# A change to a kernel

A Trainium2 kernel in raw Bass for eight cores. Each change is traced through the code before it is run; then its result is given, and at the end why.

## The inputs

From the reference program:

~~~python
kernel_name = 'mk_prb_d1_jaxref_1024_1ae2ae'
def setup_inputs(seed: int = 0):
    np.random.seed(seed)
    _w = jnp.asarray
    def _L0_attn_setup():
        import jax, jax.numpy as jnp
        import numpy as np
        D_MODEL = 1024
        NUM_HEADS = 16
        D_K = D_MODEL // NUM_HEADS
        key = jax.random.key(seed)
        ks = jax.random.split(key, 9)
        B, S = (2, 2048)
        s = 1.0 / np.sqrt(D_MODEL)
        x = jax.random.normal(ks[0], (B, S, D_MODEL), dtype=jnp.float32)
        wq = jax.random.normal(ks[1], (D_MODEL, D_MODEL), dtype=jnp.float32) * s
        wk = jax.random.normal(ks[2], (D_MODEL, D_MODEL), dtype=jnp.float32) * s
        wv = jax.random.normal(ks[3], (D_MODEL, D_MODEL), dtype=jnp.float32) * s
        wo = jax.random.normal(ks[4], (D_MODEL, D_MODEL), dtype=jnp.float32) * s
        bq = jax.random.normal(ks[5], (D_MODEL,), dtype=jnp.float32) * 0.01
        bk = jax.random.normal(ks[6], (D_MODEL,), dtype=jnp.float32) * 0.01
        bv = jax.random.normal(ks[7], (D_MODEL,), dtype=jnp.float32) * 0.01
        bo = jax.random.normal(ks[8], (D_MODEL,), dtype=jnp.float32) * 0.01
        return {'x': x, 'wq': wq, 'bq': bq, 'wk': wk, 'bk': bk, 'wv': wv, 'bv': bv, 'wo': wo, 'bo': bo}
    _L0_attn_in = _L0_attn_setup()
    def _L0_ffn_setup():
        import jax, jax.numpy as jnp
        import numpy as np
        CAPACITY_FACTOR = 0.5
        key = jax.random.key(seed)
        ks = jax.random.split(key, 5)
        B, S, D, F = (4, 4096, 1024, 4096)
        scale_in = 1.0 / np.sqrt(D)
        scale_ff = 1.0 / np.sqrt(F)
        return {'hidden_states': jax.random.normal(ks[0], (B, S, D), dtype=jnp.float32), 'w_router': jax.random.normal(ks[1], (D,), dtype=jnp.float32) * scale_in, 'W1': jax.random.normal(ks[2], (D, F), dtype=jnp.float32) * scale_in, 'b1': jnp.zeros((F,), dtype=jnp.float32), 'W2': jax.random.normal(ks[3], (F, D), dtype=jnp.float32) * scale_ff, 'b2': jnp.zeros((D,), dtype=jnp.float32)}
    _L0_ffn_in = _L0_ffn_setup()
    _d = {
        "L0_attn_x": _L0_attn_in["x"],
        "L0_attn_wq": _L0_attn_in["wq"],
        "L0_attn_bq": _L0_attn_in["bq"],
        "L0_attn_wk": _L0_attn_in["wk"],
        "L0_attn_bk": _L0_attn_in["bk"],
        "L0_attn_wv": _L0_attn_in["wv"],
        "L0_attn_bv": _L0_attn_in["bv"],
        "L0_attn_wo": _L0_attn_in["wo"],
        "L0_attn_bo": _L0_attn_in["bo"],
        "L0_ffn_w_router": _L0_ffn_in["w_router"],
        "L0_ffn_W1": _L0_ffn_in["W1"],
        "L0_ffn_b1": _L0_ffn_in["b1"],
        "L0_ffn_W2": _L0_ffn_in["W2"],
        "L0_ffn_b2": _L0_ffn_in["b2"],
    }
    _x0 = _d["L0_attn_x"]
    _d["L0_attn_x"] = jax.random.normal(jax.random.fold_in(jax.random.key(seed), 1), (32, 2048, 1024), dtype=_x0.dtype)
    del _x0
    return _d
~~~

## The kernel

This version passes the check below. Parts that the changes do not touch are left out, as marked.

~~~python
import contextlib
import numpy as np
import ml_dtypes
import concourse.bass as bass
from concourse.bass import IndirectOffsetOnAxis as IOA
import concourse.mybir as mybir
from concourse.bass_utils import run_bass_kernel_spmd
F32 = mybir.dt.float32
BF16 = mybir.dt.bfloat16
U32 = mybir.dt.uint32
AF = mybir.ActivationFunctionType
ALU = mybir.AluOpType
# ... lines 13 to 18 left out
    def up(self, event=None, n=1):
        self.count += n
        if event is not None:
            self.values[self.name, event] = self.count
        return self.handle, n
    def at(self, event):
        if self.counting:
            return self.handle, 1
        return self.handle, self.values[self.name, event]
    def name_now(self, event):
        self.values[self.name, event] = self.count
    def now(self):
        return self.handle, self.count
PAIRS = 8
CHUNKS = 4
STEPS = 8
ROWSTEPS = PAIRS * CHUNKS * STEPS
W1SLOTS = 8
TOKSLOTS = 3
WQSLOTS = 4
RING = 4
COST = {"q": 8, "k": 8, "v": 8, "o": 8, "f1": 8, "f2": 8, "ot": 2, "gt": 2, "xt": 2, "fl": 0, "p7": 1, "o7": 1}
def row_projections(r, p):
    return [(w, r, p, n) for w in ("q", "k", "v") for n in range(4)]
def first_projections(r):
    units = [("xt", r, t) for t in range(8)]
    for n in range(4):
        units += [("q", r, 0, n), ("k", r, 0, n), ("v", r, 0, n)]
# ... lines 47 to 52 stand in the diff
    for i, mt in enumerate(tiles):
        if i + 1 < len(tiles):
            units.append(("ot", r, tiles[i + 1]))
        units += [("o", r, mt, 0), ("o", r, mt, 1)]
    return units
def feed_forward(r, ahead):
    head = ahead[-4:]
    units = ahead[:-4]
    for m in range(4):
        units += head[m:m + 1] + [("gt", r, m)]
    for ch in range(2):
        units += [("f1", r, ch, f) for f in range(32)]
        units += [("fl", r, ch, 0), ("fl", r, ch, 1)]
        if ch == 0:
            units += [("gt", r, m) for m in range(4, 7)]
        for s in range(8):
            units += [("f2", r, ch, s, i) for i in range(4)]
            if ch == 0 and s == 0:
                units.append(("gt", r, 7))
    return units
class Plan:
    def __init__(self, R):
# ... lines 75 to 83 stand in the diff
            self.step[u] = self.N
        self.order = self.before + [u for f in self.fill for u in f] + self.after
# ... lines 86 to 96 stand in the diff
            return self.first_ffn(r) if unit[2] < 4 else 0
        if kind == "fl" and unit[3] == 1:
            return self.step[("fl", r, unit[2], 0)] + 1
        if kind == "f2":
            return self.step[("f1", r, unit[2], 31)] + 2
        return 0
    def rows_stored(self, r, mt):
        if r == self.R - 1 and mt >= 8:
            return r * ROWSTEPS + 192 + 8 * (mt // 4 + 1)
        return r * ROWSTEPS + 224 + 8 * (mt // 4 + 1)
    def place_row(self, r):
# ... lines 108 to 119 left out
        for l in range(ROWSTEPS):
# ... lines 121 to 124 left out
            while True:
# ... lines 126 to 140 left out
                if cost > 0 and credit < cost / 2 and not (queue is part and l % 32 >= 28) and l < ROWSTEPS - 1:
                    break
                unit = queue.pop(0)
                self.fill[g].append(unit)
                self.step[unit] = g
                credit -= cost
                left -= cost
        assert not stream and not any(quota)
    def banks(self):
# ... lines 150 to 156 stand in the diff
            else:
                self.turn[u] = len(self.turns)
                self.turns.append(u)
        self.token_tiles = [u for u in self.order if u[0] in ("ot", "gt", "xt")]
        self.token_index = {u: n for n, u in enumerate(self.token_tiles)}
# ... lines 162 to 168 stand in the diff
        pool = [[] for _ in range(N + 1)]
        vec = [[] for _ in range(N + 1)]
        act = [[] for _ in range(N + 1)]
        def put(plan, s, *task):
            plan[min(max(s, 0), N)].append(task)
        for n, u in enumerate(self.token_tiles):
            if n < 16:
                continue
            s = step[self.token_tiles[n - TOKSLOTS]]
            if u[0] == "ot":
                put(sp, max(s, self.rows_stored(u[1], u[2]) + 1), "tok", n)
            elif u[0] == "xt":
                put(sp, max(s, self.ln_step(u[1], u[2]) + 5), "tok", n)
            else:
                put(pool, max(s, self.rank_step(u[1], 15) + 6), "gather", n)
        for r in range(R):
# ... lines 185 to 191 stand in the diff
                for s8 in range(8):
                    i = (2 * r + ch) * 8 + s8
                    s = step[self.f2_unit(i - 2)] if i >= 2 else 78 + i
                    put(sp, s, "w2", i)
            put(sp, step[("f1", r, 1, 31)], "wo", r)
        for n in range(R * PAIRS * 3):
            if n >= WQSLOTS:
                put(sp, step[self.wq_units(n - WQSLOTS)], "wq", n)
            if n % 3 == 2 and n >= 6:
                put(sp, step[self.wq_units(n - 6)], "bv", n // 3)
        for g in range(0, N - 2 * STEPS, STEPS):
            put(sp, g + STEPS, "ostage", g // STEPS)
        for r in range(R):
# ... lines 205 to 209 left out
            if r + 1 < R:
                for t in range(16):
                    a = self.ln_step(r + 1, t)
                    put(sp, a - 4, "x", r + 1, t)
                    put(vec, a, "stats", r + 1, t)
                    put(pool, a, "pow", r + 1, t)
                    put(vec, a + 1, "norm", r + 1, t)
                    put(vec, a + 2, "xn", r + 1, t)
                    put(pool, a + 3, "base", r + 1, t)
                    put(sp, a + 3, "xnst", r + 1, t)
                    put(sp, a + 4, "basest", r + 1, t)
                a = self.ln_step(r + 1, 15)
                put(act, a + 3, "gate", r + 1)
# ... lines 223 to 229 stand in the diff
            k1 = self.rank_step(r, 15)
            put(sp, k1 + 2, "combld", r)
            put(vec, k1 + 5, "index", r)
            for ch in range(2):
                g = step[("f2", r, ch, 7, 3)]
                for i in range(4):
# ... lines 236 to 247 stand in the diff
            put(pool, step[self.wq_units(n - WQSLOTS)] - 10, "cvwq", n)
        for n in range(4):
            put(pool, 140 + 4 * n, "cvwq", n)
# ... lines 251 to 253 left out
        rank = {"pow": 0, "gather": 1, "scatter": 1, "oadd": 2, "oadd7": 3, "comb": 3, "cvw1": 4, "cvwq": 4, "cvw2": 4, "cvwo": 4, "base": 5,
                "tok": 0, "w1": 1, "w2": 1, "wq": 1, "bv": 1, "wo": 1, "bo": 1, "x": 2, "ostage": 3, "scst": 2, "scld": 2, "combld": 2, "xnst": 4, "basest": 4}
        for tasks in sp + pool:
            tasks.sort(key=lambda t: rank[t[0]])
        self.sp, self.pool, self.vec, self.act = sp, pool, vec, act
    def f1_unit(self, i):
        return ("f1", i // 64, i // 32 % 2, i % 32)
    def f2_unit(self, i):
        return ("f2", i // 16, i // 8 % 2, i % 8, 3)
    def wq_units(self, n):
        return (("q", "k", "v")[n % 3], n // 24, n // 3 % 8, 3)
def build_program(S, D, F, R):
    values = {}
    plan = Plan(R)
    _write_program(S, D, F, R, plan, values, True)
    return _write_program(S, D, F, R, plan, values, False)
def _write_program(S, D, F, R, plan, values, counting):
    ST = S // 128
    DT = D // 128
    FT = F // 128
    SEL = S // 2
    NMS = SEL // 128
    N = plan.N
# ... lines 277 to 279 left out
        return nc.dram_tensor(name, shape, dt, kind="ExternalInput").ap()
    def scratch(name, shape, dt):
        return nc.dram_tensor(name, shape, dt, kind="Internal").ap()
# ... lines 283 to 295 left out
    id_h = din("ident", [128, 128], BF16)
    lt_h = din("lower", [128, 128])
    tok_h = din("tokens", [128, ST])
# ... lines 299 to 305 left out
    combd = scratch("combd", [S, 2], F32)
    out_rows = out_hbm.rearrange("r s d -> (r s) d")
    def signal(name):
# ... lines 309 to 315 stand in the diff
    BASE0, XN0 = signals("BASE0", 2), signal("XN0")
    TOK, GATH = signals("TOK", TOKSLOTS), signals("GATH", TOKSLOTS)
    WQ0, WQL, BVL = signals("WQ0", WQSLOTS), signals("WQL", WQSLOTS), signals("BVL", 2)
    W1L, W2L = signals("W1L", W1SLOTS), signals("W2L", 2)
    WOL, BOL = signal("WOL"), signal("BOL")
    OSTG = signals("OSTG", 2)
    OADD, OADD7, SCAT = signals("OADD", 2), signal("OADD7"), signals("SCAT", 4)
    SCST, SCLD, COMBW, COMBR = signal("SCST"), signal("SCLD"), signal("COMBW"), signal("COMBR")
    FILL, SCORE, VALUE, END = signal("FILL"), signal("SCORE"), signal("VALUE"), signal("END")
    ACT, VEC, POOL = signal("ACT"), signal("VEC"), signal("POOL")
    def sb(name, shape, dt=F32):
        return est.enter_context(nc.sbuf_tensor(name, shape, dt))
    bq_sb, bk_sb, b1_sb = sb("bq_sb", [128, DT]), sb("bk_sb", [128, DT]), sb("b1_sb", [128, FT])
    hb1 = sb("hb1", [128, FT])
    b2_sb, wr_sb = sb("b2_sb", [128, D]), sb("wr_sb", [128, D])
# ... lines 331 to 341 stand in the diff
    rka, rkb, rkc = sb("rka", [128, ST]), sb("rkb", [128, ST]), sb("rkc", [128, ST])
    rk_u = sb("rk_u", [128, ST], U32)
    comb_sb = sb("comb_sb", [128, ST, 2])
    comb2 = sb("comb2", [128, 2, NMS, 2])
    idxu = sb("idxu", [128, 2, NMS], U32)
    rec = sb("rec", [128, 2, 4])
    wq_sb = sb("wq_sb", [128, WQSLOTS, DT, 128], BF16)
    xn_T = sb("xn_T", [128, DT, S], BF16)
    q_sb, k_sb = sb("q_sb", [128, 2, S], BF16), sb("k_sb", [128, 2, S], BF16)
    v_sb = sb("v_sb", [128, 2, ST, 2, 66], BF16)
    attn = sb("attn", [128, 2, 2, 2, 512], BF16)
    ostg = sb("ostg", [128, 2, 4, 128], BF16)
    with nc.sbuf_tensor("xn0", [128, ST, D], BF16) as xn0:
# ... lines 355 to 359 left out
    with nc.sbuf_tensor("s16", [2 * ST, 128], F32) as s16:
        pass
    xnb = sb("xnb", [128, 2, D], BF16)
    tok = sb("tok", [128, TOKSLOTS, D], BF16)
    xng_T = sb("xng_T", [128, DT, 512], BF16)
    with nc.sbuf_tensor("x0", [128, ST, D], F32) as x0:
        pass
    with contextlib.ExitStack() as es:
        bo_sb = es.enter_context(nc.sbuf_tensor("bo_sb", [128, D], F32))
        oT = es.enter_context(nc.sbuf_tensor("oT", [128, 2, DT, 128], BF16))
# ... lines 370 to 375 left out
    ps_s = [est.enter_context(nc.psum_tensor(f"ps_s{k}", [128, 1024], F32)) for k in range(2)]
    ps_v = est.enter_context(nc.psum_tensor("ps_v", [128, 2, 512], F32))
    with contextlib.ExitStack() as es:
        ps_t = [es.enter_context(nc.psum_tensor(f"ps_t{k}", [128, DT, 128], BF16)) for k in range(2)]
    ps_f = [est.enter_context(nc.psum_tensor(f"ps_f{k}", [128, 512], F32)) for k in range(2)]
    def step_of(g):
        return g // ROWSTEPS, g // 32 % PAIRS, g // STEPS % CHUNKS, g % STEPS
    def x_tile(r, t):
        return x0[:, t, :] if r == 0 else xst[:, t % 2, :]
    def landed_x(r, t):
        return X0[t].at((r, t)) if r == 0 else XLD[t % 2].at((r, t))
    def stored_base(r, t):
        return BASE0[t // 8].at("all") if r == 0 else BASEST[t % 2].at((r, t))
    def wq_index(r, p, w):
        return (r * PAIRS + p) * 3 + w
    conversions = [("wq", n) for n in range(4, 6)]
    for tasks in plan.pool:
# ... lines 393 to 398 stand in the diff
        if q == 2:
            return [ps_v[:, 0, :], ps_v[:, 1, :]]
        return [ps_f[(len(plan.turns) + n) % 2][:, :] for n in range(2)]
    def end_tile(q):
        return (gy, gs)[q % 2][:, q // 2 * 2:q // 2 * 2 + 2, :].rearrange("p a c -> p (a c)")
    def weights_there(w):
# ... lines 405 to 411 stand in the diff
        def load_wq(n):
            eng.wait_ge(*FILL.at(plan.wq_units(n - WQSLOTS)))
            eng.wait_ge(*converted("wq", n % 24))
# ... lines 415 to 421 stand in the diff
            if kind == "tok":
                n = t[1]
                u = plan.token_tiles[n]
                eng.wait_ge(*FILL.at(plan.token_tiles[n - TOKSLOTS]))
                if u[0] == "ot":
                    eng.wait_ge(*OSTG[u[2] // 4 % 2].at(plan.rows_stored(u[1], u[2]) // STEPS - 1))
                    src = od[u[1] % 2]
                else:
                    eng.wait_ge(*XNST[u[2] % 2].at((u[1], u[2])))
                    src = xnd[u[1] % 2]
                eng.dma_start(out=tok[:, n % TOKSLOTS, :], in_=src[u[2] * 128:(u[2] + 1) * 128, :]).then_inc(*TOK[n % TOKSLOTS].up(n, 16))
            elif kind == "w1":
                i = t[1]
                f = i % 32
                if i >= W1SLOTS:
                    eng.wait_ge(*FILL.at(plan.f1_unit(i - W1SLOTS)))
                if i < W1SLOTS:
                    eng.wait_ge(*XN0.at("all"))
                elif i % 64 < W1SLOTS:
                    eng.wait_ge(*FILL.at(("o", i // 64 - 1, 15, 1)))
                eng.wait_ge(*converted("w1", f // 2))
                eng.dma_start(out=w1_sb[:, i % W1SLOTS].rearrange("p k m -> p (k m)"), in_=w1d[f]).then_inc(*W1L[i % W1SLOTS].up(i, 16))
            elif kind == "w2":
                i = t[1]
                if i >= 2:
                    eng.wait_ge(*FILL.at(plan.f2_unit(i - 2)))
                else:
                    eng.wait_ge(*BASE0[1].at("all"))
# ... lines 450 to 455 left out
            elif kind == "wo":
                r = t[1]
                eng.wait_ge(*FILL.at(("f1", r, 1, 31)))
                eng.wait_ge(*converted("wo", 0))
                eng.dma_start(out=w1_sb[:, :, :, :].rearrange("p k a b -> p (k a b)"), in_=wod).then_inc(*WOL.up(r, 16))
            elif kind == "bo":
                r = t[1]
                eng.wait_ge(*FILL.at(("f2", r, 1, 7, 3)))
                eng.dma_start(out=bo_sb[:, :], in_=bo_h).then_inc(*BOL.up(r, 16))
            elif kind == "x":
# ... lines 466 to 468 left out
                elif r > 1:
                    eng.wait_ge(*BASEST[k % 2].at((r - 1, ST - 2 + k)))
                eng.dma_start(out=xst[:, k % 2, :], in_=x_hbm[r, k * 128:(k + 1) * 128, :]).then_inc(*XLD[k % 2].up((r, k), 16))
            elif kind == "xnst":
                r, k = t[1], t[2]
                eng.wait_ge(*VEC.at(("xn", r, k)))
                if k == 0 and r > 1:
                    eng.wait_ge(*FILL.at(("gt", r - 2, NMS - 1)))
                eng.dma_start(out=xnd[r % 2][k * 128:(k + 1) * 128, :], in_=xnb[:, k % 2, :]).then_inc(*XNST[k % 2].up((r, k), 16))
                XNST[k % 2].name_now(("row", r))
            elif kind == "basest":
                r, k = t[1], t[2]
                eng.wait_ge(*POOL.at(("base", r, k)))
                if r == 0:
                    eng.dma_start(out=out_hbm[r, k * 128:(k + 1) * 128, :], in_=x0[:, k, :]).then_inc(*BASE0[k // 8].up("all", 16))
# ... lines 484 to 486 left out
            elif kind == "ostage":
                b = t[1]
                r, p, c, _ = step_of(b * STEPS)
                eng.wait_ge(*VEC.at(("norm", b)))
                if r > 1 and p == 0 and c < 2:
                    eng.wait_ge(*FILL.at(("ot", r - 2, ST - 1)))
                eng.dma_start(out=od[r % 2, c * 512:(c + 1) * 512, p * 128:(p + 1) * 128].rearrange("(q p) d -> p q d", p=128), in_=ostg[:, b % 2]).then_inc(*OSTG[b % 2].up(b, 16))
            elif kind == "scst":
# ... lines 495 to 498 left out
                eng.dma_start(out=scd[0].rearrange("(t p) -> t p", p=128), in_=s16[r % 2 * ST:(r % 2 + 1) * ST, :]).then_inc(*SCST.up(r, 16))
            elif kind == "scld":
                r = t[1]
                eng.wait_ge(*SCST.at(r))
                if r == 0:
                    eng.wait_ge(*BASE0[0].at("all"))
                else:
                    eng.wait_ge(*FILL.at(("f2", r - 1, 1, 7, 3)))
                eng.dma_start(out=sB[:, :], in_=scd[0].partition_broadcast(128)).then_inc(*SCLD.up(r, 16))
            elif kind == "combld":
                r = t[1]
                eng.wait_ge(*COMBW.at(r))
                if r > 1:
# ... lines 512 to 521 stand in the diff
        for dst, src in ((wr_sb, wr_h), (b2_sb, b2_h), (lt_sb, lt_h)):
            eng.dma_start(out=dst[:, :], in_=src).then_inc(*LATE.up("all", 16))
        eng.dma_start(out=comb_sb[:, :, 0:1], in_=tok_h.unsqueeze(2), allow_slow_non_contiguous=True).then_inc(*LATE.up("all", 16))
        load_bv(1)
        for t in range(ST):
            eng.wait_ge(*ACT.at(("xn0", t)))
            eng.dma_start(out=xnd[0][t * 128:(t + 1) * 128, :], in_=xn0[:, t, :]).then_inc(*XN0.up("all", 16))
        for g in range(N + 1):
            for t in plan.sp[g]:
                task(t)
        for sem in BASEST:
            eng.wait_ge(*sem.at(("row", R - 1)))
        for sem in SCAT:
            eng.wait_ge(*sem.at((R - 1, 1)))
        for mt in (6, 7):
            eng.wait_ge(*OADD[mt % 2].at((R - 1, mt)))
        eng.wait_ge(*OADD7.at("all"))
        for sem in BASE0:
            eng.wait_ge(*sem.at("all"))
    def pool_program(eng):
        done = [0]
        def convert(name, out, in_):
            k = done[0]
            done[0] += 1
# ... lines 546 to 554 stand in the diff
                power(t[1], t[2])
            elif kind == "base":
                r, k = t[1], t[2]
                eng.wait_ge(*VEC.at(("dot", r, k)))
                if r == 0:
                    eng.wait_ge(*ACT.at(("xn0", k)))
                eng.tensor_scalar(x_tile(r, k), x_tile(r, k), r1p[:, k:k + 1], nmr[:, k:k + 1], ALU.mult, ALU.add).then_inc(*POOL.up(("base", r, k)))
            elif kind == "gather":
                n = t[1]
                _, r, m = plan.token_tiles[n]
                eng.wait_ge(*VEC.at(("index", r)))
                eng.wait_ge(*FILL.at(plan.token_tiles[n - TOKSLOTS]))
                if r == 0:
                    eng.wait_ge(*XN0.at("all"))
# ... lines 569 to 574 left out
            elif kind == "scatter":
# ... lines 576 to 580 left out
                eng.indirect_dma_start(
                    out=out_rows, out_offset=IOA(idxu[:, r % 2, m:m + 1], 0), in_=y_sb[:, m % 4, :], in_offset=None,
                    compute_op=ALU.add, element_offset=r * S * D).then_inc(*SCAT[m % 4].up((r, m // 4), 16))
            elif kind == "oadd":
# ... lines 585 to 589 left out
                eng.dma_start(out=out_hbm[r, mt * 128:(mt + 1) * 128, :], in_=ost[:, mt % 2, :], accum_op=ALU.add).then_inc(*OADD[mt % 2].up((r, mt), 16))
            elif kind == "oadd7":
# ... lines 592 to 594 left out
                eng.dma_start(out=out_hbm[r, mt * 128:(mt + 1) * 128, :], in_=y_sb[:, mt % 4, :], accum_op=ALU.add).then_inc(*OADD7.up("all", 16))
# ... lines 596 to 605 left out
                convert(("wq", t[1]), wqkvd[t[1]], wqkv_h[t[1]])
            elif kind == "cvw2":
                convert(("w2", t[1]), w2d[t[1]], w2_h[t[1]])
            elif kind == "cvwo":
# ... lines 610 to 617 stand in the diff
        for g in range(N + 1):
            for t in plan.pool[g]:
                task(t)
        for q in range(4):
            mt = 12 + q
            eng.wait_ge(*(VEC if q % 2 == 0 else ACT).at(("end", q)))
            eng.wait_ge(*OADD[mt % 2].at((R - 1, mt)))
            eng.dma_start(out=out_hbm[R - 1, mt * 128:(mt + 1) * 128, :], in_=end_tile(q), accum_op=ALU.add).then_inc(*OADD7.up("all", 16))
    def tensor_program(eng):
# ... lines 627 to 632 stand in the diff
            kind = u[0]
            if kind == "fl":
# ... lines 635 to 641 stand in the diff
                if p == 0:
                    eng.wait_ge(*(ACT if r == 0 else VEC).at(("xnT", r, 4 * n + 3)))
                if n == 0:
                    eng.wait_ge(*weights_there(w))
                for k in range(DT):
                    mm = eng.matmul(bank[:, :], wq_sb[:, w % WQSLOTS, k, :], xn_T[:, k, n * 512:(n + 1) * 512], start=(k == 0), stop=(k == DT - 1))
            elif kind == "v":
                _, r, p, n = u
# ... lines 650 to 658 left out
            elif kind in ("xt", "ot", "gt"):
                n = plan.token_index[u]
                if n < 16:
                    eng.wait_ge(*ACT.at(("xn0", n)))
                    src = xn0[:, n, :]
                else:
                    eng.wait_ge(*(GATH if kind == "gt" else TOK)[n % TOKSLOTS].at(n))
                    src = tok[:, n % TOKSLOTS, :]
# ... lines 667 to 669 left out
            elif kind == "p7":
                _, r, c = u
                b = (r * PAIRS + PAIRS - 1) * CHUNKS + c
                eng.wait_ge(*VEC.at(("norm", b)))
                tb = ps_t[plan.turn[u] % 2]
                for q in range(8):
                    mm = eng.transpose(tb[:, q, :], ostg[:, b % 2, q % 4, :], id_sb[:, :])
            elif kind == "o7":
                _, r, mt, n = u
                if mt % 4 == 0 and n == 0:
                    eng.wait_ge(*VEC.at(("oT7", r, mt // 4)))
                mm = eng.matmul(bank[:, :], oT[:, mt // 4 % 2, mt % 4, :], wo_sb[:, DT - 1, n * 512:(n + 1) * 512], start=True, stop=True)
            elif kind == "o":
# ... lines 683 to 689 stand in the diff
            elif kind == "f1":
                _, r, ch, f = u
                i = (2 * r + ch) * 32 + f
                if f == 0:
                    eng.wait_ge(*VEC.at(("xngT", r, 4 * ch + 3)))
                eng.wait_ge(*W1L[i % W1SLOTS].at(i))
                for k in range(DT):
                    mm = eng.matmul(bank[:, :], w1_sb[:, i % W1SLOTS, k, :], xng_T[:, k, :], start=(k == 0), stop=(k == DT - 1))
            else:
                _, r, ch, s, i = u
# ... lines 700 to 704 left out
                for f in range(FT):
                    mm = eng.matmul(bank[:, i * 128:(i + 1) * 128], h_sb[:, f, i * 128:(i + 1) * 128], w2_sb[:, n % 2, f, :], start=(f == 0), stop=(f == FT - 1))
            mm.then_inc(*FILL.up(u))
# ... lines 708 to 714 stand in the diff
                    eng.wait_ge(*ACT.at(("exp", g - 1, i)))
                for par in range(2):
                    mm = eng.matmul(ps_s[i][:, par * 512:(par + 1) * 512], k_sb[64 * par:64 * par + 64, p % 2, kt * 128:(kt + 1) * 128],
                                    q_sb[64 * par:64 * par + 64, p % 2, c * 512:(c + 1) * 512], start=True, stop=True)
                mm.then_inc(*SCORE.up((g, i)))
        def value(g):
# ... lines 721 to 727 stand in the diff
                kt = 2 * j + i
                eng.wait_ge(*ACT.at(("exp", g, i)))
                for par in range(2):
                    for q in range(4):
                        mm = eng.matmul(ps_v[:, par, q * 65:(q + 1) * 65], attn[:, g % 2, i, par, q * 128:(q + 1) * 128], v_sb[:, p % 2, kt, par, 0:65],
# ... lines 733 to 739 stand in the diff
        for g in range(N):
            if g + 1 < N:
                score(g + 1)
            for u in plan.fill[g]:
                unit(u)
            value(g)
        for u in plan.after:
            unit(u)
        eng.wait_ge(*VEC.at(("oT7", R - 1, 3)))
# ... lines 749 to 754 left out
    def scalar_program(eng):
        def exps(g):
            for i in range(2):
                eng.activation(attn[:, g % 2, i].rearrange("p a q -> p (a q)"), ps_s[i][:, :], AF.Exp, scale=0.125)._wait_ge(*SCORE.at((g, i))).then_inc(*ACT.up(("exp", g, i)))
        def square(r, ch, f):
# ... lines 760 to 764 left out
            eng.activation(gs[:, i, :], gy[:, i, :], AF.Square)._wait_ge(*VEC.at(("y", r, ch, f))).then_inc(*ACT.up(("square", r, ch, f)))
        def tanh(r, ch, f):
            i = f % RING
            eng.activation(gs[:, i, :], gs[:, i, :], AF.Tanh, scale=8.0 * GA * GB)._wait_ge(*VEC.at(("z", r, ch, f))).then_inc(*ACT.up(("tanh", r, ch, f)))
# ... lines 769 to 773 left out
        def unit(u):
            if u[0] == "f1":
                gelu(u[1], u[2], u[3])
# ... lines 777 to 789 stand in the diff
                exps(g + 1)
            for u in plan.fill[g]:
                unit(u)
            for kind, r in plan.act[g]:
                eng.activation(gth[:, :], sc[:, r % 2, :], AF.Tanh, scale=0.5)._wait_ge(*VEC.at(("score", r))).then_inc(*ACT.up(("gate", r)))
        eng.activation(end_tile(1), ps_s[1][:, :], AF.Identity)._wait_ge(*END.at(1)).then_inc(*ACT.up(("end", 1)))
        eng.wait_ge(*END.at(3))
        for n in range(2):
            eng.activation(end_tile(3)[:, n * 512:(n + 1) * 512], end_bank(3)[n], AF.Identity).then_inc(*ACT.up(("end", 3)))
    def empty0(eng, t):
        turn = plan.turn["xt", 0, t]
        eng.activation(xn_T[:, :, t * 128:(t + 1) * 128], ps_t[turn % 2][:, :, :], AF.Identity)._wait_ge(*FILL.at(("xt", 0, t))).then_inc(*ACT.up(("out of bank", turn)))
        ACT.name_now(("xnT", 0, t))
    def vector_program(eng):
        def v(inst, event=None):
# ... lines 805 to 833 stand in the diff
                eng.wait_ge(*SCST.at(r - 1))
            if t >= 2:
                eng.wait_ge(*XNST[t % 2].at((r, t - 2)))
            elif r > 1:
                eng.wait_ge(*XNST[t % 2].at((r - 1, ST - 2 + t)))
            dot(r, t)
        def normed(r, t):
# ... lines 841 to 846 stand in the diff
                v(eng.transpose(s16[:, 32 * b:32 * b + 32], sc[32 * b:32 * b + 32, :, :].rearrange("p a t -> p (a t)")), ("turned", r))
        def rank(r, t):
            own = sc[:, r % 2, t:t + 1]
            c = slice(t, t + 1)
            if t == 0:
                eng.wait_ge(*ACT.at(("gate", r)))
                if r > 0:
                    eng.wait_ge(*COMBW.at(r - 1))
                v(eng.tensor_scalar(comb_sb[:, :, 1:2], gth[:, :].unsqueeze(2), 0.5, 0.5, ALU.mult, ALU.add))
# ... lines 856 to 861 left out
        def index(r):
            eng.wait_ge(*COMBR.at(r))
            v(eng.tensor_copy(idxu[:, r % 2, :], comb2[:, r % 2, :, 0:1].rearrange("p k c -> p (k c)")), ("index", r))
        def gated(r, m):
            v(eng.tensor_single_scalar(y_sb[:, m % 4, :], y_sb[:, m % 4, :], comb2[:, r % 2, m, 1:2], ALU.mult), ("gated", r, m))
        def hidden(r, ch, f):
            i = f % RING
            eng.wait_ge(*ACT.at(("tanh", r, ch, f)))
            if ch == 0 and f == 0:
                if r == 0:
                    for sem in BASE0:
                        eng.wait_ge(*sem.at("all"))
# ... lines 874 to 881 left out
        def gelu(r, ch, slot, u=None):
            if slot >= 4:
                hidden(r, ch, slot - 4)
            if u is not None:
                turn = plan.turn[u]
                eng.wait_ge(*FILL.at(u))
                if r == 0 and ch == 0 and slot == 0:
                    eng.wait_ge(*XN0.at("all"))
                v(eng.tensor_scalar(gy[:, slot % RING, :], ps_f[turn % 2][:, :], 0.5, hb1[:, slot:slot + 1], ALU.mult, ALU.add), ("y", r, ch, slot))
                VEC.name_now(("out of bank", turn))
            if 2 <= slot <= 33:
                inner(r, ch, slot - 2)
        def tiles_o(r):
            return [u[2] for u in plan.order if u[0] == "ot" and u[1] == r]
        def unit(u):
            kind = u[0]
            if kind == "f1":
                gelu(u[1], u[2], u[3], u)
                return
            if kind == "fl":
# ... lines 902 to 908 stand in the diff
            bank = ps_f[turn % 2]
            eng.wait_ge(*FILL.at(u))
            if kind in ("q", "k"):
                _, r, p, n = u
                dst, bias = (q_sb, bq_sb) if kind == "q" else (k_sb, bk_sb)
                v(eng.tensor_single_scalar(dst[:, p % 2, n * 512:(n + 1) * 512], bank[:, :], bias[:, p:p + 1], ALU.add), out)
            elif kind == "v":
                _, r, p, n = u
                i = r * PAIRS + p
                eng.wait_ge(*BVL[i % 2].at(i))
                v(eng.tensor_add(v_sb[:, p % 2, 4 * n:4 * n + 4, :, 0:64], bank[:, :].rearrange("p (t h c) -> p t h c", t=4, h=2),
                                 bv_sb[:, i % 2, :].rearrange("p (h c) -> p h c", h=2).unsqueeze(1).to_broadcast([128, 4, 2, 64])), out)
            elif kind == "xt":
                _, r, t = u
                v(eng.tensor_copy(xn_T[:, :, t * 128:(t + 1) * 128], ps_t[turn % 2][:, :, :]), out)
                VEC.name_now(("xnT", r, t))
            elif kind == "gt":
# ... lines 926 to 935 stand in the diff
                VEC.name_now(("oT7", r, c))
            elif kind == "o7":
                _, r, mt, n = u
# ... lines 939 to 941 left out
                v(eng.tensor_copy(y_sb[:, mt % 4, n * 512:(n + 1) * 512], bank[:, :]), out)
                VEC.name_now(("last part", r, mt, n))
            elif kind == "o":
                _, r, mt, n = u
# ... lines 946 to 952 left out
            else:
                _, r, ch, s, _ = u
# ... lines 955 to 966 left out
        def task(t):
# ... lines 968 to 978 left out
            elif kind == "turn":
                turn_scores(t[1])
            elif kind == "index":
                index(t[1])
            elif kind == "gated":
                gated(t[1], t[2])
        v(eng.memset(half[:, :], -0.5))
# ... lines 986 to 1009 stand in the diff
            for u in plan.fill[g]:
                unit(u)
            for t in plan.vec[g]:
                task(t)
        divide(N // STEPS - 1)
        for u in plan.after:
            unit(u)
        eng.wait_ge(*END.at(0))
        v(eng.tensor_copy(end_tile(0), ps_s[0][:, :]), ("end", 0))
# ... lines 1019 to 1029 left out
def _host_layouts(inputs, n_cores):
# ... lines 1031 to 1033 left out
    D, F = W1.shape
    DT, FT = D // 128, F // 128
    S = x.shape[1]
# ... lines 1037 to 1056 left out
    B = x.shape[0]
    R = B // n_cores
    return [dict(com, x=np.ascontiguousarray(x[c * R:(c + 1) * R]))
            for c in range(n_cores)]
def kernel(**inputs):
    x = inputs["L0_attn_x"]
    B, S, D = x.shape
# ... lines 1064 to 1069 left out
~~~

## The check

Each version is built for the chip and then run in the instruction-level simulator with its race detector on. The run must end, and the outputs must be finite and agree with the reference within bounds. A version can fail by a data race, a semaphore race, a deadlock, NaN or inf, wrong values, a read of memory that it has not written, or a refusal by the build. The simulator fills memory that was never written with NaN and refuses most reads of bytes that still belong to an earlier tile.

## Change 1, to the kernel above

~~~diff
--- before.py
+++ after.py
@@ -47,6 +47,16 @@
         if n < 2:
             units += [("xt", r, t) for t in range(4 * n + 8, 4 * n + 12)]
     return units
+def very_first_projections():
+    units = [("xt", 0, t) for t in range(5)]
+    for n in range(4):
+        for i, w in enumerate("qkv"):
+            units.append((w, 0, 0, n))
+            if n < 3:
+                units.append(("xt", 0, 4 * n + 5 + i))
+        if n < 2:
+            units.append(("xt", 0, 4 * n + 8))
+    return units
 def out_projection(r, tiles):
     tiles = list(tiles)
     units = [("ot", r, tiles[0])]
@@ -75,9 +85,10 @@
         self.R = R
         self.N = R * ROWSTEPS
         self.fill = [[] for _ in range(self.N + 1)]
-        self.before = [u for u in first_projections(0)]
+        self.before = very_first_projections()
         self.after = [("p7", R - 1, 3)]
         self.step = {u: -1 for u in self.before}
+        self.early = [u for u in self.before if u[0] != "xt"]
         for r in range(R):
             self.place_row(r)
         for u in self.after:
@@ -86,11 +97,11 @@
         self.banks()
         self.loads()
     def first_ffn(self, r):
-        return r * ROWSTEPS + (36 if r == 0 else 44)
+        return r * ROWSTEPS + (51 if r == 0 else 55)
     def ready(self, unit):
         kind, r = unit[0], unit[1]
         if kind in ("ot", "o"):
-            return self.rows_stored(r, unit[2]) + 3
+            return self.rows_stored(r, unit[2]) + (5 if r == self.R - 1 else 3)
         if kind == "p7":
             return r * ROWSTEPS + 224 + 8 * (unit[2] + 1) + 1
         if kind == "gt":
@@ -150,7 +161,7 @@
         self.turn = {}
         self.turns = []
         for u in self.order:
-            if u[0] == "fl":
+            if u[0] == "fl" or u in self.early:
                 continue
             if u[0] == "f2" and u[4] > 0:
                 self.turn[u] = len(self.turns) - 1
@@ -162,7 +173,7 @@
     def ln_step(self, r, t):
         return (r - 1) * ROWSTEPS + 16 + 12 * t
     def rank_step(self, r, t):
-        return r * ROWSTEPS + (12 + t if r == 0 else 4 + 2 * t)
+        return r * ROWSTEPS + (20 + 3 * t // 2 if r == 0 else 3 + 3 * t)
     def loads(self):
         N, R, step = self.N, self.R, self.step
         sp = [[] for _ in range(N + 1)]
@@ -185,7 +196,7 @@
             for ch in range(2):
                 for f in range(32):
                     i = (2 * r + ch) * 32 + f
-                    s = step[self.f1_unit(i - W1SLOTS)] if i >= W1SLOTS else 16 + 2 * i
+                    s = step[self.f1_unit(i - W1SLOTS)] if i >= W1SLOTS else 24 + 2 * i
                     if ch == 0 and f < W1SLOTS and r > 0:
                         s = step[("o", r - 1, 15, 1)]
                     put(sp, s, "w1", i)
@@ -223,7 +234,7 @@
                 put(vec, a + 3, "turn", r + 1)
                 put(sp, a + 4, "scst", r + 1)
             k0 = self.rank_step(r, 0)
-            put(sp, k0 - (2 if r == 0 else 4), "scld", r)
+            put(sp, max(k0 - 4, r * ROWSTEPS) if r else 18, "scld", r)
             for t in range(16):
                 put(vec, self.rank_step(r, t), "rank", r, t)
                 put(pool, self.rank_step(r, t), "comb", r, t)
@@ -236,12 +247,12 @@
                     put(vec, g + 1 + i // 2, "gated", r, 4 * ch + i)
                     put(pool, g + 2 + i // 2, "scatter", r, 4 * ch + i)
         for t in range(16):
-            put(vec, t // 2, "dot0", t)
-            put(pool, t // 2 + 1, "base", 0, t)
-            put(sp, t // 2 + 2, "basest", 0, t)
-        put(act, 9, "gate", 0)
-        put(vec, 8, "turn", 0)
-        put(sp, 9, "scst", 0)
+            put(vec, t, "dot0", t)
+            put(pool, t + 1, "base", 0, t)
+            put(sp, t + 2, "basest", 0, t)
+        put(act, 17, "gate", 0)
+        put(vec, 16, "turn", 0)
+        put(sp, 17, "scst", 0)
         for k in range(16):
             put(pool, 1 + 3 * k, "cvw1", k)
         for n in range(6, 24):
@@ -309,7 +320,7 @@
         return Signal(est.enter_context(nc.semaphore(name)), name, values, counting)
     def signals(name, n):
         return [signal(f"{name}{k}") for k in range(n)]
-    CONST, LATE = signal("CONST"), signal("LATE")
+    IDL, CONST, LATE = signal("IDL"), signal("CONST"), signal("LATE")
     CONV = signals("CONV", 2)
     X0 = signals("X0", 16)
     XLD, BASEST, XNST = signals("XLD", 2), signals("BASEST", 2), signals("XNST", 2)
@@ -331,11 +342,11 @@
     id_sb = sb("id_sb", [128, 128], BF16)
     lt_sb = sb("lt_sb", [128, 128])
     bv_sb = sb("bv_sb", [128, 2, 128])
-    half = sb("half", [128, 1])
+    half = sb("half", [128, 2])
     bn6 = sb("bn6", [128, 2, 6])
     mv = sb("mv", [128, ST, 2])
     ve, r0, rt = sb("ve", [128, ST]), sb("r0", [128, ST]), sb("rt", [128, ST])
-    nm, nmr, r1p = sb("nm", [128, ST]), sb("nmr", [128, ST]), sb("r1p", [128, ST])
+    nmr, r1p = sb("nmr", [128, ST]), sb("r1p", [128, ST])
     r_sb, dots = sb("r_sb", [128, ST]), sb("dots", [128, ST])
     sc = sb("sc", [128, 2, ST])
     gth = sb("gth", [128, ST])
@@ -393,6 +404,13 @@
         conversions += [(t[0][2:], t[1]) for t in tasks if t[0] in ("cvw1", "cvwq", "cvw2", "cvwo")]
     def converted(kind, n):
         return CONV[conversions.index((kind, n)) % 2].at((kind, n))
+    def early_bank(u):
+        j = plan.early.index(u)
+        return ps_s[j // 2 % 2][:, j % 2 * 512:j % 2 * 512 + 512]
+    def left_early(u):
+        return (VEC if u[0] == "v" else ACT).at(("early", u))
+    def projected(u):
+        return left_early(u) if u in plan.early else VEC.at(("out of bank", plan.turn[u]))
     def end_bank(q):
         if q < 2:
             return [ps_s[q][:, 0:512], ps_s[q][:, 512:1024]]
@@ -405,7 +423,7 @@
         return WQ0[w].at(w) if w < WQSLOTS else WQL[w % WQSLOTS].at(w)
     def emptied(turn):
         u = plan.turns[turn]
-        if u[0] == "xt" and u[1] == 0:
+        if u[0] == "ot" or u[0] == "xt" and u[1] == 0:
             return ACT.at(("out of bank", turn))
         return VEC.at(("out of bank", turn))
     def sync_program(eng):
@@ -415,7 +433,7 @@
             eng.dma_start(out=wq_sb[:, n % WQSLOTS].rearrange("p k m -> p (k m)"), in_=wqkvd[n % 24]).then_inc(*WQL[n % WQSLOTS].up(n, 16))
         def load_bv(i):
             if i >= 2:
-                eng.wait_ge(*VEC.at(("out of bank", plan.turn[plan.wq_units(3 * i - 4)])))
+                eng.wait_ge(*projected(plan.wq_units(3 * i - 4)))
             eng.dma_start(out=bv_sb[:, i % 2, :], in_=bv_h[i % PAIRS]).then_inc(*BVL[i % 2].up(i, 16))
         def task(t):
             kind = t[0]
@@ -512,10 +530,10 @@
                     for sem in SCAT:
                         eng.wait_ge(*sem.at((r - 2, 1)))
                 eng.dma_start(out=comb2[:, r % 2], in_=combd[0:SEL].rearrange("(k p) c -> p k c", p=128)).then_inc(*COMBR.up(r, 16))
-        eng.dma_start(out=id_sb[:, :], in_=id_h).then_inc(*CONST.up("all", 16))
+        eng.dma_start(out=id_sb[:, :], in_=id_h).then_inc(*IDL.up("ident", 16))
         for t in range(ST):
             eng.dma_start(out=x0[:, t, :], in_=x_hbm[0, t * 128:(t + 1) * 128, :]).then_inc(*X0[t].up((0, t), 16))
-            if t == 4:
+            if t == 9:
                 for dst, src in ((bq_sb, bq_h), (bk_sb, bk_h), (b1_sb, b1_h)):
                     eng.dma_start(out=dst[:, :], in_=src).then_inc(*CONST.up("all", 16))
                 load_bv(0)
@@ -546,9 +564,9 @@
             if k >= 2:
                 eng.wait_ge(*CONV[k % 2].now())
             eng.dma_start(out=out, in_=in_).then_inc(*CONV[k % 2].up(name, 16))
-        def power(r, t):
+        def power(r, t, n=1):
             eng.wait_ge(*VEC.at(("var", r, t)))
-            eng.tensor_tensor(r0[:, t:t + 1], ve[:, t:t + 1], half[:, 0:1], ALU.pow).then_inc(*POOL.up(("pow", r, t)))
+            eng.tensor_tensor(r0[:, t:t + n], ve[:, t:t + n], half[:, 0:n], ALU.pow).then_inc(*POOL.up(("pow", r, t)))
         def task(t):
             kind = t[0]
             if kind == "pow":
@@ -610,8 +628,8 @@
                 convert(("wo", 0), wod, wo_h)
         for n in range(WQSLOTS):
             eng.dma_start(out=wq_sb[:, n].rearrange("p k m -> p (k m)"), in_=wqkv_h[n]).then_inc(*WQ0[n].up(n, 16))
-        for t in range(ST):
-            power(0, t)
+        for t in range(0, ST, 2):
+            power(0, t, 2)
             if t in (8, 10):
                 n = 4 + (t - 8) // 2
                 convert(("wq", n), wqkvd[n], wqkv_h[n])
@@ -627,6 +645,10 @@
         def heads_of(u):
             return DT - 1 if u[1] == R - 1 and u[2] >= 8 else DT
         def bank_free(u):
+            if u in plan.early:
+                if plan.early.index(u) >= 4:
+                    eng.wait_ge(*left_early(plan.early[plan.early.index(u) - 4]))
+                return
             if plan.turn[u] >= 2:
                 eng.wait_ge(*emptied(plan.turn[u] - 2))
         def unit(u):
@@ -635,7 +657,7 @@
                 return
             if kind != "f2" or u[4] == 0:
                 bank_free(u)
-            bank = ps_f[plan.turn[u] % 2]
+            bank = early_bank(u) if u in plan.early else ps_f[plan.turn[u] % 2]
             if kind in ("q", "k"):
                 _, r, p, n = u
                 w = wq_index(r, p, 0 if kind == "q" else 1)
@@ -683,7 +705,7 @@
                 _, r, mt, n = u
                 if n == 0:
                     eng.wait_ge(*WOL.at(r))
-                    eng.wait_ge(*VEC.at(("oT", r, mt)))
+                    eng.wait_ge(*ACT.at(("oT", r, mt)))
                 heads = heads_of(u)
                 for k in range(heads):
                     mm = eng.matmul(bank[:, :], oT[:, mt % 2, k, :], wo_sb[:, k, n * 512:(n + 1) * 512], start=(k == 0), stop=(k == heads - 1))
@@ -708,7 +730,10 @@
         def score(g):
             r, p, c, j = step_of(g)
             if c == 0 and j == 0:
-                eng.wait_ge(*VEC.at(("out of bank", plan.turn["k", r, p, 3])))
+                eng.wait_ge(*projected(("k", r, p, 3)))
+                if g == 0:
+                    for u in plan.early[-4:]:
+                        eng.wait_ge(*left_early(u))
             for i in range(2):
                 kt = 2 * j + i
                 if g > 0:
@@ -721,7 +746,7 @@
             r, p, c, j = step_of(g)
             if j == 0:
                 if c == 0:
-                    eng.wait_ge(*VEC.at(("out of bank", plan.turn["v", r, p, 3])))
+                    eng.wait_ge(*projected(("v", r, p, 3)))
                 if g > 0:
                     eng.wait_ge(*VEC.at(("norm", g // STEPS - 1)))
             for i in range(2):
@@ -733,7 +758,7 @@
                                         start=(kt == 0 and q == 0), stop=(kt == ST - 1), skip_group_check=True)
             mm.then_inc(*VALUE.up(g))
         eng.wait_ge(*VEC.at("ones"))
-        eng.wait_ge(*CONST.at("all"))
+        eng.wait_ge(*IDL.at("ident"))
         for u in plan.before:
             unit(u)
         score(0)
@@ -777,13 +802,29 @@
             elif u[0] == "fl":
                 gelu(u[1], u[2], 32 + 2 * u[3])
                 gelu(u[1], u[2], 33 + 2 * u[3])
-        eng.wait_ge(*CONST.at("all"))
+            elif u[0] == "ot":
+                _, r, mt = u
+                turn = plan.turn[u]
+                eng.activation(oT[:, mt % 2], ps_t[turn % 2][:, :, :], AF.Identity)._wait_ge(*FILL.at(u)).then_inc(*ACT.up(("out of bank", turn)))
+                ACT.name_now(("oT", r, mt))
+        def early(u):
+            kind, _, _, n = u
+            dst, bias = (q_sb, bq_sb) if kind == "q" else (k_sb, bk_sb)
+            if u == plan.early[0]:
+                eng.wait_ge(*CONST.at("all"))
+            eng.activation(dst[:, 0, n * 512:(n + 1) * 512], early_bank(u), AF.Identity, bias=bias[:, 0:1])._wait_ge(*FILL.at(u)).then_inc(*ACT.up(("early", u)))
         for t in range(ST):
             eng.wait_ge(*X0[t].at((0, t)))
             eng.activation(xn0[:, t, :], x0[:, t, :], AF.Identity, bias=nmr[:, t:t + 1], scale=r_sb[:, t:t + 1])._wait_ge(*VEC.at(("r1p", 0, t))).then_inc(*ACT.up(("xn0", t)))
             if t > 0:
                 empty0(eng, t - 1)
+            if t > 4 and t % 4 == 1:
+                early(("q", 0, 0, t // 4 - 1))
+            if t > 4 and t % 4 == 2:
+                early(("k", 0, 0, t // 4 - 1))
         empty0(eng, ST - 1)
+        early(("q", 0, 0, 3))
+        early(("k", 0, 0, 3))
         exps(0)
         for g in range(N):
             if g + 1 < N:
@@ -805,29 +846,37 @@
             if VEC.count:
                 inst._wait_ge(*VEC.now())
             inst.then_inc(*VEC.up(event))
-        def stats(r, t):
+        def moments(r, t):
             eng.wait_ge(*landed_x(r, t))
             for k in range(2):
                 v(eng.bn_stats(bn6[:, k, :], x_tile(r, t)[:, k * 512:(k + 1) * 512]))
             v(eng.bn_aggr(mv[:, t, :], bn6[:, :, :]))
+        def stats(r, t):
+            moments(r, t)
             if r > 0 and t == 0:
                 eng.wait_ge(*POOL.at(("base", r - 1, ST - 1)))
             v(eng.tensor_scalar(ve[:, t:t + 1], mv[:, t, 1:2], 1.0, 1e-5, ALU.mult, ALU.add), ("var", r, t))
         def scale(r, t):
             c = slice(t, t + 1)
             eng.wait_ge(*POOL.at(("pow", r, t)))
-            for src, dst in ((r0, rt), (rt, r_sb)):
-                v(eng.tensor_mul(dst[:, c], src[:, c], src[:, c]))
-                v(eng.tensor_mul(dst[:, c], dst[:, c], ve[:, c]))
-                v(eng.tensor_scalar(dst[:, c], dst[:, c], -0.5, 1.5, ALU.mult, ALU.add))
-                v(eng.tensor_mul(dst[:, c], dst[:, c], src[:, c]))
-            v(eng.tensor_scalar(nm[:, c], mv[:, t, 0:1], -1.0, None, ALU.mult))
-            v(eng.tensor_mul(nmr[:, c], nm[:, c], r_sb[:, c]))
+            v(eng.scalar_tensor_tensor(rt[:, c], r0[:, c], ve[:, c], r0[:, c], ALU.mult, ALU.mult))
+            v(eng.tensor_scalar(rt[:, c], rt[:, c], -0.5, 1.5, ALU.mult, ALU.add))
+            v(eng.tensor_mul(r_sb[:, c], rt[:, c], r0[:, c]))
+            v(eng.scalar_tensor_tensor(nmr[:, c], mv[:, t, 0:1], -1.0, r_sb[:, c], ALU.mult, ALU.mult))
             v(eng.tensor_scalar(r1p[:, c], r_sb[:, c], 1.0, None, ALU.add), ("r1p", r, t))
+        def scale_two(t):
+            c = slice(t, t + 2)
+            eng.wait_ge(*POOL.at(("pow", 0, t)))
+            v(eng.tensor_mul(rt[:, c], r0[:, c], r0[:, c]))
+            v(eng.tensor_mul(rt[:, c], rt[:, c], ve[:, c]))
+            v(eng.tensor_scalar(rt[:, c], rt[:, c], -0.5, 1.5, ALU.mult, ALU.add))
+            v(eng.tensor_mul(r_sb[:, c], rt[:, c], r0[:, c]))
+            v(eng.scalar_tensor_tensor(nmr[:, c], mv[:, c, 0:1].rearrange("p t c -> p (t c)"), -1.0, r_sb[:, c], ALU.mult, ALU.mult))
+            v(eng.tensor_scalar(r1p[:, c], r_sb[:, c], 1.0, None, ALU.add), ("r1p", 0, t))
+            VEC.name_now(("r1p", 0, t + 1))
         def dot(r, t):
             c = slice(t, t + 1)
-            v(eng.scalar_tensor_tensor(xnb[:, t % 2, :], x_tile(r, t), nm[:, c], wr_sb[:, :], ALU.add, ALU.mult, accum_out=dots[:, c]), ("dot", r, t))
-            v(eng.tensor_mul(sc[:, r % 2, c], dots[:, c], r_sb[:, c]), ("score", r))
+            v(eng.scalar_tensor_tensor(xnb[:, t % 2, :], x_tile(r, t), mv[:, t, 0:1], wr_sb[:, :], ALU.subtract, ALU.mult, accum_out=dots[:, c]), ("dot", r, t))
         def norm_rows(r, t):
             scale(r, t)
             if t == 0 and r > 1:
@@ -841,6 +890,7 @@
             v(eng.tensor_scalar(xnb[:, t % 2, :], x_tile(r, t), r_sb[:, t:t + 1], nmr[:, t:t + 1], ALU.mult, ALU.add), ("xn", r, t))
             VEC.name_now(("dot", r, t))
         def turn_scores(r):
+            v(eng.tensor_mul(sc[:, r % 2, :], dots[:, :], r_sb[:, :]), ("score", r))
             if r > 0:
                 eng.wait_ge(*XNST[0].at((r, ST - 2)))
             for b in range(4):
@@ -902,7 +952,7 @@
                 gelu(u[1], u[2], 32 + 2 * u[3])
                 gelu(u[1], u[2], 33 + 2 * u[3])
                 return
-            if kind == "f2" and u[4] < 3 or kind == "xt" and u[1] == 0:
+            if kind == "f2" and u[4] < 3 or kind == "xt" and u[1] == 0 or kind == "ot":
                 return
             turn = plan.turn[u]
             out = ("out of bank", turn)
@@ -926,10 +976,6 @@
                 _, r, m = u
                 v(eng.tensor_copy(xng_T[:, :, m % 4 * 128:(m % 4 + 1) * 128], ps_t[turn % 2][:, :, :]), out)
                 VEC.name_now(("xngT", r, m))
-            elif kind == "ot":
-                _, r, mt = u
-                v(eng.tensor_copy(oT[:, mt % 2], ps_t[turn % 2][:, :, :]), out)
-                VEC.name_now(("oT", r, mt))
             elif kind == "p7":
                 _, r, c = u
                 v(eng.tensor_copy(oT[:, c % 2, 0:4], ps_t[turn % 2][:, 0:4, :]), out)
@@ -986,24 +1032,27 @@
         v(eng.memset(sc[:, :, :], 0.0))
         v(eng.memset(rka[:, :], 0.0))
         v(eng.memset(v_sb[:, :, :, :, 64:65], 1.0), "ones")
-        units = list(plan.before)
-        def projections0():
-            while units and units[0][0] != "xt":
-                unit(units.pop(0))
-        for t in range(ST):
-            stats(0, t)
+        def early(u):
+            _, _, _, n = u
+            if n == 0:
+                eng.wait_ge(*BVL[0].at(0))
+            eng.wait_ge(*FILL.at(u))
+            v(eng.tensor_add(v_sb[:, 0, 4 * n:4 * n + 4, :, 0:64], early_bank(u).rearrange("p (t h c) -> p t h c", t=4, h=2),
+                             bv_sb[:, 0, :].rearrange("p (h c) -> p h c", h=2).unsqueeze(1).to_broadcast([128, 4, 2, 64])), ("early", u))
+        for t in range(0, ST, 2):
+            moments(0, t)
+            moments(0, t + 1)
+            v(eng.tensor_scalar(ve[:, t:t + 2], mv[:, t:t + 2, 1:2].rearrange("p t c -> p (t c)"), 1.0, 1e-5, ALU.mult, ALU.add), ("var", 0, t))
             if t > 0:
-                scale(0, t - 1)
-            if t == 1:
-                eng.wait_ge(*CONST.at("all"))
-                v(eng.tensor_scalar(hb1[:, :], b1_sb[:, :], 0.5, None, ALU.mult))
-            while units and units[0][0] == "xt" and units[0][2] < t - 1:
-                units.pop(0)
-                projections0()
-        scale(0, ST - 1)
+                scale_two(t - 2)
+            if t > 8 and t % 4 == 2:
+                early(("v", 0, 0, t // 4 - 2))
+        scale_two(ST - 2)
+        eng.wait_ge(*CONST.at("all"))
+        v(eng.tensor_scalar(hb1[:, :], b1_sb[:, :], 0.5, None, ALU.mult))
+        early(("v", 0, 0, 2))
+        early(("v", 0, 0, 3))
         eng.wait_ge(*LATE.at("all"))
-        for u in units:
-            unit(u)
         for g in range(N):
             if g % STEPS == 0 and g > 0:
                 divide(g // STEPS - 1)
~~~

### Trace

1. Hunks in order.
 - `very_first_projections` gives a new order for row 0. `early` lists its twelve q/k/v units.
 - `first_ffn`, `ready` and `rank_step` move steps. `banks` gives early units no turn.
 - `loads`: w1 at `24 + 2 * i`, scld at 18. Row-0 tasks move from `t // 2` to `t`: dot0 at t, base at t+1, basest at t+2, turn at 16, gate and scst at 17.
 - New semaphore IDL. `half` becomes [128,2]; `nm` is removed.
 - `early_bank` uses the four banks of `ps_s`; `left_early`, `projected` and `emptied` choose the engine.
 - `load_bv` waits on `projected`; the bias loads move to t==9.
 - `power` takes n columns, called two at a time for row 0.
 - Tensor: `bank_free`, bank choice, oT wait on ACT, score/value waits, IDL wait.
 - Scalar: copies "ot" and early q/k. Vector: `moments`, `scale_two`, a shorter `scale`, `dot` on `mv`, score in `turn_scores`, early v, "ot" branch removed.

2. Start order on the tensor engine: xt0-4, q0, xt5, k0, xt6, v0, xt7, xt8, q1, xt9, k1, xt10, v1, xt11, xt12, q2, xt13, k2, xt14, v2, xt15, q3, k3, v3. The sixteen xt tiles stay in order, so `token_index` is still 0 to 15 and their turns are 0 to 15.

3. Early banks. Unit j uses bank j%4, and from j=4 waits for `plan.early[j - 4]`. First trip: k1 (j=4) waits for q0 to leave. Middle: q2 (j=6) waits for v0. Last: v3 (j=11) waits for k2. Does the start cycle?
 - Scalar: q0, k0 at t=5, 6; q1, k1 at 9, 10; q2, k2 at 13, 14; q3, k3 after `empty0(eng, ST - 1)`.
 - Vector: v0 at t=10 after `scale_two(8)`, v1 at t=14 after `scale_two(12)`, v2 and v3 after `scale_two(14)`.
 - v0 needs only xt6, whose scale came at t=8. q2 needs v0's copy at t=10 and xt12, whose `xn0` needs `scale_two(12)`, before v1. v1 needs k0's bank, left on scalar at t=6. v2 needs k1, left at t=10. q3 needs `empty0` of 15 and v1. No cycle in the printed start.

4. `score(0)` overwrites the `ps_s` banks. It waits on `left_early` of v2, q3, k3, v3, which use banks 0, 1, 2, 3. Every older reader of a bank was waited for by the bank's next unit. The q and k copies run on ScalarE, strict FIFO by the Trainium skill's tensor-engine page, so k3's count covers all q copies. Closed.

5. IDL and CONST. The tensor engine uses only `id_sb` of that group and waits for 16 on IDL. Scalar waits `CONST.at("all")` before its first early copy; vector waits it before `hb1`. `early` v waits `BVL[0]`. Closed.

6. `power(0, t, 2)` reads `ve[:, t:t+2]`, both written by the instruction named `("var", 0, t)`. `half[:, 0:2]` is filled by the memset of `half[:, :]`, earlier in the VEC count. `t in (8, 10)` still occurs with step 2, so the conversions 4 and 5 are issued. `("r1p", 0, t + 1)` is named by `name_now`. Closed.

7. `load_bv(2)` asks for `wq_units(2)` = ("v",0,0,3), which has no turn; `projected` returns the VEC early event. Closed.

8. The moved row-0 tasks against row 1's layernorm. `ln_step(1, 0)` = (1-1)*256 + 16 + 0 = 16, unchanged. R = 32/8 = 4, so `r + 1 < R` holds at r = 0. Thus
 - `put(pool, a, "pow", r + 1, t)` puts pow(1,0) in pool[16];
 - `put(vec, a, "stats", r + 1, t)` puts stats(1,0) in vec[16].
 The new `put(pool, t + 1, "base", 0, t)` at t=15 puts base(0,15) in pool[16] too. It was `15 // 2 + 1` = 8 before.

9. Which comes first in pool[16]? `tasks.sort(key=lambda t: rank[t[0]])` with "pow" at 0 and "base" at 5. pow(1,0) is first, then cvw1 (1+3*5=16), then base(0,15). `for t in plan.pool[g]: task(t)` emits them in that order.

10. What does pow(1,0) wait for? `power` begins `eng.wait_ge(*VEC.at(("var", r, t)))` with (1,0). Its producer is in `stats(1, 0)`:
 - `moments(r, t)`;
 - `if r > 0 and t == 0: eng.wait_ge(*POOL.at(("base", r - 1, ST - 1)))`, that is base(0,15);
 - only then the `tensor_scalar` named `("var", r, t)`.
 The vector stream stops there until POOL reaches base(0,15)'s count.

11. Can POOL reach that count otherwise? The recorded value is the count at base(0,15)'s `up`, which lies after the `up` of pow(1,0) in the pool stream. POOL is raised only by pool instructions, each by one, and a wait on the pool's own stream stops everything behind it. With pow(1,0) unissued POOL stays at least two short. `at` returns the same recorded value in the second pass, so the number is exact.

12. Can VEC reach var(1,0) otherwise? Its value is the count at that `tensor_scalar`'s `up`, and all VEC increments are in vector program order. The wait stands directly before it. So pool waits for vector's var(1,0), vector for pool's base(0,15), and base(0,15) stands behind the pool wait. The cycle does not depend on timing. The dispatch lines of the vector `task` are left out, but `("stats", 1, 0)` can only produce the var event through `stats`, the sole remaining definition for r > 0.

13. Did the unchanged version avoid this? Its base(0,15) was in pool[8], eight steps before pow(1,0), so the wait was met. The fault comes from the move alone.

14. Remaining places. `dot` now reads `mv[:, t, 0:1]`; dot0(15) is at vector step 15 and stats(1,t) rewrites `mv` from 16, same engine with a VEC wait on each. `turn_scores(0)` at 16 multiplies all `dots` by `r_sb`; scale(1,0) comes at step 17, after. `oT` is written by scalar under `FILL.at(u)` and read under `ACT.at(("oT", r, mt))`; `emptied` names ACT for "ot". The `scalar_tensor_tensor` inputs are fp32 in SBUF, all starting at partition 0. No earlier race or refusal appears in the printed lines.

15. Weighing. The hold between pow(1,0), var(1,0) and base(0,15) is certain on every schedule and is met near step 16 of 1024. Nothing found earlier fails. The forecast is a hang with the pool and vector engines waiting on each other.

Verdict before the run: it deadlocks (chance of passing: 3 in 100).

### Result

The version deadlocked.

~~~text
DeadlockException: Deadlock detected!
simulate(): machine quiescent with 17 timeline(s) still parked — deadlock:
  core 0 I-161: parked on SemWait { wait: SyncWait { sync_type: semaphore, id: 176, ant_name: Some("VEC"), wait_mode: sem_ge_imm, wait_value: Some(154), wait_reg: None }, receive_overhead_ns: 0 }
  core 0 I-2493: parked on SemWait { wait: SyncWait { sync_type: semaphore, id: 176, ant_name: Some("VEC"), wait_mode: sem_ge_imm, wait_value: Some(149), wait_reg: None }, receive_overhead_ns: 8 }
  core 0 I-4525: parked on SemWait { wait: SyncWait { sync_type: semaphore, id: 175, ant_name: Some("ACT"), wait_mode: sem_ge_imm, wait_value: Some(80), wait_reg: None }, receive_overhead_ns: 12 }
  core 0 I-48817: parked on SemWait { wait: SyncWait { sync_type: semaphore, id: 176, ant_name: Some("VEC"), wait_mode: sem_ge_imm, wait_value: Some(150), wait_reg: None }, receive_overhead_ns: 8 }
[cut]
~~~

## Trying a fix

Steps 8 to 12 found it. I-2493 at VEC 149 is pow(1,0) awaiting var(1,0). VEC 150 is the score in turn_scores(0), VEC 154 its last transpose, ACT 80 exp(19,0) behind the gate. The vector line is cut. Row-0 base(0,15) must precede pow(1,0) in the pool stream.

~~~diff
--- before.py
+++ after.py
@@ -249,5 +249,5 @@
         for t in range(16):
             put(vec, t, "dot0", t)
-            put(pool, t + 1, "base", 0, t)
+            put(pool, min(t + 1, 15), "base", 0, t)
             put(sp, t + 2, "basest", 0, t)
         put(act, 17, "gate", 0)
~~~

base(0,15) joins base(0,14) in pool[15], ahead of pow(1,0). It waits for dot0(15) in vec[15], which needs nothing from pool step 15 or later, so the cycle is gone. Sync had already passed the row-1 load at step 12, since it reached scst at 17. Counts and space are unchanged. What remains is a race or stall in later rows or left-out lines that the early stop hid; that is the smaller risk. Chance of passing: 81 in 100.

The patched version read memory that it had not written, or went out of bounds.

~~~text
RuntimeError: Attempt to read data for sbuf tensor s16 (id: 47) accessed memory that's potentially conflicting with
  - xnb (line 338, 
~~~

### A second try, on top of the first

The first fault is gone, and one that it hid now shows: a read of s16 met bytes that belong to xnb; the message is cut there. s16's block closes before xnb is allocated, so the two share bytes. The reader is scst(0), in sp[17] since the change. In vec[17] norm(1,0) calls dot(1,0), which writes xnb[:, 0, :]. Its SCST wait stands under `if t == 0 and r > 1:`, so r = 1 skips it. Before, scst at 9 and scld at 10, which waits for SCST, preceded x(1,0) at 12 in the sync stream, and that load ordered the vector write. With scst at 17 and scld at 18 this is lost. The wait must cover r = 1; placing it at the write holds whatever the schedule.

~~~diff
--- before.py
+++ after.py
@@ -880,5 +880,5 @@
         def norm_rows(r, t):
             scale(r, t)
-            if t == 0 and r > 1:
+            if t == 0 and r > 0:
                 eng.wait_ge(*SCST.at(r - 1))
             if t >= 2:
~~~

dot(1,0) now waits until the store of row 0's scores has read s16. scst(0) needs only turn_scores(0) in vec[16] and sync work up to step 17, none of which seems to need norm(1,0), so no new cycle is expected. Later rows already had this wait, and no count changes. The remaining risk is another order that rested on the early scst or scld in left-out lines. Chance of passing: 80 in 100.

The patched version passed the check.

The pass bears out both repairs together; the first alone did not pass, and the second was not run without it. Nothing was run on a chip. The patches cure both faults: `base(0,15)` precedes `pow(1,0)`, and `norm(1,0)` waits for the score store. They give up a separate pool step for the last base and the overlap of that store with `norm(1,0)`. That vec[17] runs `norm_rows` rests on left-out dispatch lines.

## Why change 1 failed

A wait can be met only if its producer does not stand behind it, through other engines, in an in-order stream. Equal steps fall back on `rank`, where "pow" precedes "base". The starting kernel was protected by base(0,15) at pool step 8.

The second rule concerns shared bytes: the next writer must be ordered after the last reader. `s16` and `xnb` overlap, and `if t == 0 and r > 1:` left row 1 to an order that came from elsewhere. In the starting kernel scld was at `k0 - 2`, which is 10, and its wait for SCST held sync before x(1,0) at 12. The wait on `landed_x` in `stats`, which the change moved into `moments`, passed that on to vector. The change put scld at 18 and left the load at 12, and it moved `rank(0,0)`, which also waits for SCLD, from 12 to 20, behind `norm(1,0)` at 17; so the protection went without a line of `norm_rows` changing.

A chip would hang on the first fault too (not run): the waits are unsatisfiable in two in-order streams, a cause of hangs that the Trainium skill's page on debugging hangs lists first. On the second it could store wrong scores, if the vector write came before the read.

The trace in hindsight. Steps 8 to 12 decided the verdict, and they hold. The pool count is short by exactly two, for pow(1,0) and base(0,15), within the trace's "at least two short". Step 12 leaned on the left-out dispatch in the vector `task`; the three VEC waits of the first message fit its reading. The run got past the start, so the early banks of step 3 did not hang.

Step 14 missed the second fault, which the deadlock hid. It placed `scale(1,0)` at step 17 and compared it with the reads of `r_sb`, but did not follow `norm_rows` on to its write of `xnb`. Its closing sentence speaks only of an earlier race or refusal, and this fault lies at step 17, behind the hold, so that sentence is not refuted. The fault could still have been read: the moved scst and scld, the alias and the `r > 1` guard are all printed. The verdict did not depend on it.

To carry over. When a change moves tasks between the steps of a static schedule, check each moved task against the tasks of its stream that it passes between the old step and the new one, and against those at the new step by the tie-break order. Follow any wait that another engine makes on the moved task. Then check each buffer that the moved task reads or writes, aliases included: an order that only the old step supplied now needs another source, which may be a wait or a place in the stream that gives the order again.
